# A change to a kernel

A Trainium2 kernel in Tile. Each change is traced through the code before it is run; then its result is given, and at the end why.

## The inputs

The reference program's inputs, by name, type and shape:

~~~text
x: float32 [1, 256, 512]
ctx_1024: float32 [1, 25088, 512]
L0_xattn_Wq: float32 [128, 512]
L0_xattn_bq: float32 [128]
L0_xattn_Wk: float32 [128, 512]
L0_xattn_bk: float32 [128]
L0_xattn_Wv: float32 [512, 512]
L0_xattn_bv: float32 [512]
L0_attn_W_kv_down: float32 [512, 128]
L0_attn_W_k_up: float32 [128, 512]
L0_attn_W_v_up: float32 [128, 512]
L0_attn_W_q: float32 [512, 512]
L0_attn_W_q_rope: float32 [512, 32]
L0_attn_W_k_rope: float32 [128, 32]
L0_attn_W_o: float32 [512, 512]
L0_ffn_gate_w: float32 [8, 512]
L0_ffn_wg: float32 [8, 512, 128]
L0_ffn_wu: float32 [8, 512, 128]
L0_ffn_wd: float32 [8, 128, 512]
~~~

## The kernel

This version passes the check below.

~~~python
import math
from contextlib import ExitStack
import numpy as np
import concourse.bass as bass
import concourse.tile as tile
from concourse import mybir
from concourse.masks import make_identity
from concourse._compat import with_exitstack
F32 = mybir.dt.float32
F32R = mybir.dt.float32r
BF16 = mybir.dt.bfloat16
AF = mybir.ActivationFunctionType
ALU = mybir.AluOpType
AX = mybir.AxisListType
PSUM = bass.MemoryType.PSUM
DRAM = bass.MemoryType.DRAM
P = 128
T = 256
D = 512
KD = D // P
NKEY = 25088
CK = 512
NCH = NKEY // CK
NT = CK // P
E = 8
NH = 16
LAG = 2
MASKED = -3.0e38
def in_order(tc):
    last = {}
    why = mybir.DependencyInfo(mybir.DependencyClass.NoSync, mybir.DependencyReason.DATA)
    for i in list(tc.nc.cur_bb.bb.instructions):
        if i.engine not in (mybir.EngineType.PE, mybir.EngineType.Activation, mybir.EngineType.DVE):
            continue
        if i.engine in last:
            tc.add_manual_dep(i, last[i.engine], why, reason="in_order")
        last[i.engine] = i.name
@with_exitstack
def body(ctx, tc, a, out, nch=NCH):
    nc = tc.nc
    mm = nc.tensor.matmul
    copy, vcopy, tt2 = nc.scalar.copy, nc.vector.tensor_copy, nc.vector.tensor_tensor
    sb = ctx.enter_context(tc.tile_pool(name="sb", bufs=1))
    psum = ctx.enter_context(tc.tile_pool(name="psum", bufs=1, space=PSUM))
    dram = ctx.enter_context(tc.tile_pool(name="dram", bufs=1, space=DRAM))
    def f(t):
        return t.bitcast(F32)
    def split(hi, lo, src):
        copy(hi, src)
        tt2(lo, src, f(hi), ALU.subtract)
    def mm3(ps, ahi, alo, bhi, blo, first, last):
        mm(ps, lhsT=ahi, rhs=bhi, start=first, stop=False)
        mm(ps, lhsT=ahi, rhs=blo, start=False, stop=False)
        mm(ps, lhsT=alo, rhs=bhi, start=False, stop=last)
    def pair(name, shape, tag=None, bufs=1):
        return [sb.tile(shape, F32R, tag=f"{tag or name}{i}", name=f"{name}_{i}", bufs=bufs) for i in range(2)]
    def bank(name):
        return psum.tile([P, D], F32, tag="b", name=name, bufs=6)
    def tmp(name):
        return sb.tile([P, D], F32, tag="tmp", name=name, bufs=2)
    def toks(t):
        return slice(t * P, (t + 1) * P)
    ident = sb.tile([P, P], F32, name="ident")
    make_identity(nc, ident)
    half = sb.tile([P, 1], F32, name="half")
    nc.gpsimd.memset(half, -0.5)
    ones = sb.tile([P, 1], F32, name="ones")
    nc.gpsimd.memset(ones, 1.0)
    x_sb = [sb.tile([P, D], F32, tag=f"x{t}", name=f"x_sb{t}") for t in range(2)]
    bq = sb.tile([P, 1], F32, name="bq")
    bk = sb.tile([P, 1], F32, name="bk")
    bv = sb.tile([P, D], F32, name="bv")
    rows = sb.tile([P, 2], F32, name="rows")
    zacc = sb.tile([P, 2, T], F32, name="zacc")
    nc.vector.memset(zacc, 0.0)
    wv = pair("wv", [P, KD * D], "wvo")
    plain = {"wkvd": D, "wqr": 4 * 64, "wkr": 64, "wku": D, "wvu": D, "wq2": KD * D, "gate": KD * E}
    pw = {n: sb.tile([P, w], F32, name=n) for n, w in plain.items()}
    trig = sb.tile([64, T], F32, name="trig")
    spill = {n: dram.tile([P, 2 * w], F32, name=f"sp_{n}") for n, w in (("wo", KD * D), ("gu", E * 2 * D), ("dn", E * D))}
    todo = [("wv", at, None, at) for at in range(0, KD * D, D)]
    todo += [("gu", at, 2 * D, at // (2 * D) * 4 * D + at % (2 * D)) for at in range(0, E * 2 * D, D)]
    todo += [("dn", at, D, 2 * at) for at in range(0, E * D, D)]
    todo += [("wo", at, KD * D, at) for at in range(0, KD * D, D)]
    mask = sb.tile([P, P], F32, name="mask")
    nc.gpsimd.memset(mask, 0.0)
    nc.gpsimd.affine_select(out=mask, in_=mask, compare_op=ALU.is_ge, fill=MASKED, base=0, pattern=[[-1, P]],
                            channel_multiplier=1)
    identr = sb.tile([P, P], F32R, name="identr")
    vcopy(identr, ident)
    iota8 = sb.tile([P, E], F32, name="iota8")
    nc.gpsimd.iota(iota8, pattern=[[1, E]], base=-E, channel_multiplier=0, allow_small_or_imprecise_dtypes=True)
    def layernorm(xn, x, tag):
        s6 = sb.tile([P, nc.vector.BN_STATS_DIM], F32, tag="s6", name=f"s6{tag}", bufs=2)
        mv = sb.tile([P, 2], F32, tag="mv", name=f"mv{tag}", bufs=2)
        rs = sb.tile([P, 1], F32, tag="rs", name=f"rs{tag}", bufs=2)
        nc.vector.bn_stats(s6, x)
        nc.vector.bn_aggr(mv, s6)
        nc.vector.tensor_scalar(rs, mv[:, 1:2], 1e-5, None, ALU.add)
        nc.gpsimd.tensor_tensor(rs, rs, half, ALU.pow)
        nc.vector.tensor_scalar(xn, x, mv[:, 0:1], rs, ALU.subtract, ALU.mult)
    def transposed(ps, src):
        for j in range(KD):
            nc.tensor.transpose(ps[:, toks(j)], src[:, toks(j)], ident)
        return ps.rearrange("p (j t) -> p j t", j=KD)
    rT, rN, sT, sN, kp, zz = {}, {}, {}, {}, {}, {}
    def load_T(c, cut=1):
        rT[c] = sb.tile([P, KD, CK], F32, tag="rT", name=f"rT{c}", bufs=2)
        for j in range(0, KD, KD // cut):
            s = slice(j, j + KD // cut)
            nc.sync.dma_start(rT[c][:, s, :], a["ctxT"][c, :, s, :])
    def load_N(c):
        rN[c] = sb.tile([P, NT, D], F32, tag="rN", name=f"rN{c}", bufs=2)
        nc.sync.dma_start(rN[c], a["ctxN"][c])
    def split_T(c, cut=1):
        sT[c] = [sb.tile([P, KD, CK], F32R, tag=f"T{i}", name=f"T{i}_{c}", bufs=2 - i) for i in range(2)]
        r = rT.pop(c)
        for j in range(0, KD, KD // cut):
            s = slice(j, j + KD // cut)
            split(sT[c][0][:, s, :], sT[c][1][:, s, :], r[:, s, :])
    def split_N(c):
        sN[c] = pair(f"N{c}", [P, NT, D], "N", 2)
        split(*sN[c], rN.pop(c))
    def kp_mm(c):
        th, tl = sT.pop(c)
        kp[c] = ps = bank(f"kp_ps{c}")
        for j in range(KD):
            mm3(ps, wk[0][:, toks(j)], wk[1][:, toks(j)], th[:, j, :], tl[:, j, :], j == 0, j == KD - 1)
    def kp_out(c):
        ps, kp[c] = kp[c], pair(f"kp{c}", [P, CK], "kp", 2)
        nc.scalar.activation(kp[c][0], ps, AF.Identity, bias=bk)
        nc.vector.scalar_tensor_tensor(kp[c][1], ps, bk, f(kp[c][0]), ALU.add, ALU.subtract)
    def scores(c, p):
        ps = bank(f"sc{c}_{p}").rearrange("p (i t) -> p i t", i=2)
        for i in range(2):
            t = toks(2 * p + i)
            mm3(ps[:, i, :], kp[c][0][:, t], kp[c][1][:, t], qp[0], qp[1], True, True)
        z = sb.tile([P, 2, T], F32, tag="z", name=f"z{c}_{p}", bufs=2)
        nc.scalar.activation(z, ps, AF.Sigmoid, scale=1.0 / math.sqrt(128.0))
        zz[c, p] = pair(f"z{c}_{p}", [P, 2, T], "z", 2 * LAG)
        tt2(zacc, zacc, z, ALU.add)
        split(*zz[c, p], z)
    def av(c, t, q):
        zh, zl = zz[c, t // 2]
        nh, nl = sN[c]
        mm3(acc[q], zh[:, t % 2, toks(q)], zl[:, t % 2, toks(q)], nh[:, t, :], nl[:, t, :],
            c == 0 and t == 0, c == nch - 1 and t == NT - 1)
    def prepare(n):
        for _ in range(min(n, len(todo))):
            name, at, apart, to = todo.pop(0)
            r = sb.tile([P, D], F32, tag="wr", name=f"r_{name}{at}", bufs=2)
            nc.sync.dma_start(r, a[name][:, at:at + D])
            if name == "wv":
                split(wv[0][:, at:at + D], wv[1][:, at:at + D], r)
                continue
            hl = pair(f"w_{name}{at}", [P, D], "w", 2)
            split(*hl, r)
            for i in range(2):
                nc.sync.dma_start(spill[name][:, to + i * apart:to + i * apart + D], f(hl[i]))
    def load_split(n, tag):
        r = sb.tile([P, D], F32, tag="wr", name=f"{n}_r", bufs=2)
        nc.sync.dma_start(r, a[n])
        return r, pair(n, [P, D], tag)
    for t in range(2):
        nc.sync.dma_start(x_sb[t], a["x"][:, t, :])
    wk_r, wk = load_split("wk", "wk")
    load_T(0, 4)
    wq_r, wq = load_split("wq", "at")
    nc.sync.dma_start(bq, a["bq"])
    nc.sync.dma_start(bk, a["bk"])
    load_N(0)
    load_T(1)
    load_N(1)
    nc.sync.dma_start(bv, a["bv"])
    acc = [psum.tile([P, D], F32, tag=f"acc{q}", name=f"acc{q}") for q in range(2)]
    xh, xl = pair("xa", [P, KD, T], "oh")
    xn = [tmp(f"xa{tt}") for tt in range(2)]
    for tt in range(2):
        layernorm(xn[tt], x_sb[tt], f"a{tt}")
    split(*wk, wk_r)
    split_T(0, 4)
    kp_mm(0)
    for tt in range(2):
        split(xh[:, :, toks(tt)], xl[:, :, toks(tt)], transposed(bank(f"xa_ps{tt}"), xn[tt]))
    split(*wq, wq_r)
    qp = pair("qp", [P, T])
    ps = bank("qp_ps")[:, :T]
    for j in range(KD):
        mm3(ps, wq[0][:, toks(j)], wq[1][:, toks(j)], xh[:, j, :], xl[:, j, :], j == 0, j == KD - 1)
    nc.scalar.activation(qp[0], ps, AF.Identity, bias=bq)
    nc.vector.scalar_tensor_tensor(qp[1], ps, bq, f(qp[0]), ALU.add, ALU.subtract)
    kp_out(0)
    split_N(0)
    scores(0, 0)
    scores(0, 1)
    split_T(1)
    per = -(-len(todo) // max(1, nch - 5))
    late = []
    for c in range(nch):
        nx = c + 1 < nch
        now = (0, 1) if c < nch - LAG else (0,)
        if c >= nch - LAG:
            late += [(c, t) for t in range(NT)]
        if c + 2 < nch:
            load_T(c + 2)
            load_N(c + 2)
        if nx:
            kp_mm(c + 1)
            split_N(c + 1)
            kp_out(c + 1)
        if c >= 2:
            prepare(per)
        if c + 2 < nch:
            split_T(c + 2)
        for t in range(NT):
            for q in now:
                av(c, t, q)
            if nx and t in (1, 2):
                scores(c + 1, t - 1)
        if c == 1:
            for n in plain:
                nc.sync.dma_start(pw[n], a[n])
            nc.sync.dma_start(trig, a["trig"])
    prepare(len(todo))
    zs = tmp("zs")[:, :T]
    tt2(zs, zacc[:, 0, :], zacc[:, 1, :], ALU.add)
    ps = bank("rows_ps")
    for tt in range(2):
        mm(ps[:, tt:tt + 1], lhsT=zs[:, toks(tt)], rhs=ones, start=True, stop=True)
    vcopy(rows, ps[:, 0:2])
    for tt in range(2):
        nc.vector.scalar_tensor_tensor(x_sb[tt], bv, rows[:, tt:tt + 1], x_sb[tt], ALU.mult, ALU.add)
    x1 = [sb.tile([P, D], F32, name=f"x1{t}") for t in range(2)]
    x2 = [None, None]
    xT = [sb.tile([P, KD, P], F32, tag=f"xT{t}", name=f"xT{t}") for t in range(2)]
    yT = [None, None]
    oh, ol = pair("o", [P, KD, T], "oh")
    xn = [None, None]
    kbd = [sb.tile([P, 2, 4, T], F32, tag="rT", name=f"kbd{i}", bufs=2) for i in range(2)]
    for i in range(2):
        nc.gpsimd.memset(kbd[i], 0.0)
    kr = sb.tile([32, T], F32, name="kr")
    rm = [pair(f"rm{tt}", [P, P * (tt + 1)]) for tt in range(2)]
    sums = sb.tile([P, 2, NH], F32, name="sums")
    gu, dn = [None] * E, [None] * E
    def load_gu(e, tag, bufs):
        gu[e] = sb.tile([P, 2, 2 * D], F32R, tag=tag, name=f"gu{e}", bufs=bufs)
        nc.sync.dma_start(f(gu[e]), spill["gu"][:, e * 4 * D:(e + 1) * 4 * D].rearrange("p (i w) -> p i w", i=2))
    def load_dn(e, tag, bufs):
        dn[e] = pair(f"dn{e}", [P, D], tag, bufs)
        for i in range(2):
            nc.sync.dma_start(f(dn[e][i]), spill["dn"][:, (2 * e + i) * D:(2 * e + i + 1) * D])
    for e, (tag, bufs) in enumerate((("T0", 2), ("T0", 2), ("T1", 1), ("rN", 2), ("rN", 2))):
        load_gu(e, tag, bufs)
    for e, tag in enumerate(("w", "w", "kp", "kp")):
        load_dn(e, tag, 2)
    def O1(tt):
        o = tmp(f"o{tt}")
        copy(o, acc[tt])
        return o
    def O2(tt, o):
        split(oh[:, :, toks(tt)], ol[:, :, toks(tt)], transposed(bank(f"o_ps{tt}"), o))
    def V(tt):
        ps = bank(f"v_ps{tt}")
        for j in range(KD):
            w = slice(j * D, (j + 1) * D)
            mm3(ps, oh[:, j, toks(tt)], ol[:, j, toks(tt)], wv[0][:, w], wv[1][:, w], j == 0, j == KD - 1)
        tt2(x1[tt], ps, x_sb[tt], ALU.add)
        xn[tt] = tmp(f"xb{tt}")
        layernorm(xn[tt], x1[tt], f"b{tt}")
    def X(tt):
        copy(xT[tt], transposed(bank(f"xb_ps{tt}"), xn[tt]))
    def prod(ps, tt, w):
        for j in range(KD):
            mm(ps, lhsT=w(j), rhs=xT[tt][:, j, :], start=j == 0, stop=j == KD - 1)
    def rotated(n, dst, ps, tt):
        c = sb.tile([32, P], F32, tag="rc", name=f"rc{n}{tt}")
        s = sb.tile([32, P], F32, tag="rsn", name=f"rsn{n}{tt}")
        tt2(c, ps[0:32], trig[0:32, toks(tt)], ALU.mult)
        tt2(s, ps[32:64], trig[32:64, toks(tt)], ALU.mult)
        tt2(dst, c, s, ALU.add)
    ckv, qr = [None] * 2, [None] * 2
    def CKV(tt):
        ps = bank(f"ckv_ps{tt}")[:, 0:P]
        prod(ps, tt, lambda j: pw["wkvd"][:, toks(j)])
        ckv[tt] = sb.tile([P, P], F32, name=f"ckv{tt}")
        copy(ckv[tt], ps)
    def QR(tt):
        ps = bank(f"qr_ps{tt}")[0:64, 0:P]
        prod(ps, tt, lambda j: pw["wqr"][:, 64 * j:64 * (j + 1)])
        qr[tt] = sb.tile([32, P], F32, name=f"qr{tt}")
        rotated("q", qr[tt], ps, tt)
    def KR(tt):
        ps = bank(f"kr_ps{tt}")[0:64, 0:P]
        mm(ps, lhsT=pw["wkr"], rhs=ckv[tt], start=True, stop=True)
        rotated("k", kr[:, toks(tt)], ps, tt)
    def K(tt):
        ps = bank(f"k_ps{tt}").rearrange("p (h g t) -> p h g t", h=2, g=2)
        for g in range(KD):
            mm(ps[:, g // 2, g % 2, :], lhsT=pw["wku"][:, toks(g)], rhs=ckv[tt], start=True, stop=True)
        for h in range(2):
            for j in range(4):
                r = slice(32 * j, 32 * j + 32)
                (copy if j % 2 else vcopy)(kbd[h][r, :, j, toks(tt)], ps[r, h])
    def VS(tt):
        ps = bank(f"vs_ps{tt}")
        mm(ps, lhsT=ckv[tt], rhs=pw["wvu"], start=True, stop=True)
        copy(vs[:, tt, :], ps)
    qps = [None, None]
    def Q(tt, g):
        if g == 0:
            qps[tt] = bank(f"q_ps{tt}").rearrange("p (g t) -> p g t", g=KD)
        prod(qps[tt][:, g, :], tt, lambda j: pw["wq2"][:, j * D + g * P:j * D + (g + 1) * P])
        if g % 2:
            copy(qs[:, tt, g - 1:g + 1, :], qps[tt][:, g - 1:g + 1, :])
    def RM(tt):
        nk = P * (tt + 1)
        ps = bank(f"rm_ps{tt}")[:, :nk]
        mm(ps, lhsT=qr[tt], rhs=kr[:, :nk], start=True, stop=True)
        r = tmp(f"rm{tt}")[:, :nk]
        tt2(r[:, tt * P:], ps[:, tt * P:], mask, ALU.add)
        if tt:
            vcopy(r[:, :P], ps[:, :P])
        split(*rm[tt], r)
    pv = [None, None]
    pr, pt = {}, {}
    def heads(tt, u):
        return (u, 0, 4) if tt == 0 else (u // 2, 2 * (u % 2), 2)
    def S(tt, u):
        g, h0, n = heads(tt, u)
        nk = P * (tt + 1)
        p3 = bank(f"s{tt}_{u}").rearrange("p (h k) -> p h k", h=n)
        mm(p3, lhsT=qs[:, tt, g, :], rhs=kbd[g // 2][:, g % 2, h0:h0 + n, :nk], start=True, stop=False)
        for i in range(2):
            mm(p3, lhsT=identr, rhs=rm[tt][i][:, None, :].broadcast_to([P, n, nk]), start=False, stop=i == 1)
        mx = sb.tile([P, 4], F32, tag="mx", name=f"mx{tt}_{u}", bufs=4)
        nc.vector.tensor_reduce(mx[:, :n], p3, AX.X, ALU.max)
        nc.vector.tensor_scalar(mx[:, :n], mx[:, :n], -0.125, None, ALU.mult)
        pr[tt, u] = sb.tile([P, D], F32, tag="wr", name=f"pr{tt}_{u}", bufs=2).rearrange("p (h k) -> p h k", h=n)
        for i in range(n):
            h = 4 * g + h0 + i
            nc.scalar.activation(pr[tt, u][:, i, :], p3[:, i, :], AF.Exp, bias=mx[:, i:i + 1], scale=0.125,
                                 accum_out=sums[:, tt, h:h + 1])
    def PT(tt, u):
        n = heads(tt, u)[2]
        ps = bank(f"pt{tt}_{u}")
        for i in range(n):
            for kt in range(tt + 1):
                nc.tensor.transpose(ps[:, toks(i * (tt + 1) + kt)], pr[tt, u][:, i, toks(kt)], ident)
        pt[tt, u] = sb.tile([P, D], F32, tag="z", name=f"pt{tt}_{u}", bufs=2)
        vcopy(pt[tt, u], ps)
    def PV(tt, u):
        g, h0, n = heads(tt, u)
        if u == 0:
            pv[tt] = psum.tile([P, KD, P], F32, tag=f"acc{tt}", name=f"pv{tt}")
        for i in range(n):
            r = slice(32 * (h0 + i), 32 * (h0 + i + 1))
            for kt in range(tt + 1):
                mm(pv[tt][r, g, :], lhsT=vs[:, kt, g * P + r.start:g * P + r.stop],
                   rhs=pt[tt, u][:, toks(i * (tt + 1) + kt)], start=kt == 0, stop=kt == tt)
    rT2, att = [None] * 2, [None] * 2
    def R(tt):
        r = sb.tile([P, NH], F32, tag="r", name=f"r{tt}")
        nc.vector.reciprocal(r, sums[:, tt, :])
        rx = tmp(f"rx{tt}")
        vcopy(rx.rearrange("p (h d) -> p h d", h=NH), r[:, :, None].broadcast_to([P, NH, 32]))
        ps = transposed(bank(f"r_ps{tt}"), rx)
        rT2[tt] = tmp(f"rT{tt}").rearrange("p (g t) -> p g t", g=KD)
        copy(rT2[tt], ps)
    def AT(tt):
        at = tmp(f"at{tt}").rearrange("p (g t) -> p g t", g=KD)
        tt2(at, pv[tt], rT2[tt], ALU.mult)
        att[tt] = [t.rearrange("p (g t) -> p g t", g=KD) for t in pair(f"at{tt}", [P, D], "at")]
        split(*att[tt], at)
    def WO(tt):
        ps = bank(f"wo_ps{tt}")
        for g in range(KD):
            w = slice(g * D, (g + 1) * D)
            mm3(ps, att[tt][0][:, g, :], att[tt][1][:, g, :], wo[0][:, w], wo[1][:, w], g == 0, g == KD - 1)
        x2[tt] = sb.tile([P, D], F32, tag=f"x{tt}", name=f"x2{tt}")
        tt2(x2[tt], ps, x1[tt], ALU.add)
        xn[tt] = tmp(f"xc{tt}")
        layernorm(xn[tt], x2[tt], f"c{tt}")
    def Y(tt):
        ps = transposed(bank(f"xc_ps{tt}"), xn[tt])
        split(yhl[0][:, :, toks(tt)], yhl[1][:, :, toks(tt)], ps)
        yT[tt] = sb.tile([P, KD, P], F32, tag=f"xT{tt}", name=f"yT{tt}")
        copy(yT[tt], ps)
    hot = [None, None]
    def LG(tt):
        ps = bank(f"lg_ps{tt}")[:, 0:E]
        for j in range(KD):
            mm(ps, lhsT=yT[tt][:, j, :], rhs=pw["gate"][:, j * E:(j + 1) * E], start=j == 0, stop=j == KD - 1)
        lg = sb.tile([P, E], F32, tag="lg", name=f"lg{tt}")
        m1 = sb.tile([P, 1], F32, tag="m1", name=f"m1{tt}")
        vcopy(lg, ps)
        nc.vector.tensor_reduce(m1, lg, AX.X, ALU.max)
        nc.vector.scalar_tensor_tensor(lg, lg, m1, iota8, ALU.is_ge, ALU.mult)
        nc.vector.tensor_reduce(m1, lg, AX.X, ALU.min)
        hot[tt] = sb.tile([P, E], F32, name=f"hot{tt}")
        nc.vector.tensor_scalar(hot[tt], iota8, m1, None, ALU.is_equal)
    fo = [None, None]
    gps, inter = {}, {}
    def GU(tt, e, i):
        if i == 0:
            gps[tt, e] = bank(f"gu{tt}_{e}").rearrange("p (e w) -> p e w", e=2)
        w = gu[e + i]
        for j in range(KD):
            s = slice(2 * j * P, 2 * (j + 1) * P)
            mm3(gps[tt, e][:, i, :], yhl[0][:, j, toks(tt)], yhl[1][:, j, toks(tt)], w[:, 0, s], w[:, 1, s],
                j == 0, j == KD - 1)
        if i == 0:
            return
        p4 = gps[tt, e].rearrange("p e (i d) -> p e i d", i=2)
        b = e // 2 % 2
        r, q = ft[:, 0, b], ft[:, 1, b]
        nc.scalar.activation(r, p4[:, :, 0, :], AF.Relu)
        nc.vector.scalar_tensor_tensor(q, p4[:, :, 0, :], 0.0, f(r), ALU.max, ALU.mult)
        for k in range(2):
            nc.vector.scalar_tensor_tensor(q[:, k, :], p4[:, k, 1, :], hot[tt][:, e + k:e + k + 1], f(q[:, k, :]),
                                           ALU.mult, ALU.mult)
    def IT(tt, e):
        b = e // 2 % 2
        ps = bank(f"it{tt}_{e}")[:, :2 * P].rearrange("p (e t) -> p e t", e=2)
        for k in range(2):
            nc.tensor.transpose(ps[:, k, :], f(ft[:, 1, b, k, :]), ident)
        split(ft[:, 2, b], ft[:, 3, b], ps)
    def DN(tt, e):
        b = e // 2 % 2
        if e == 0:
            fo[tt] = psum.tile([P, D], F32, tag=f"acc{tt}", name=f"fo{tt}")
        for k in range(2):
            mm3(fo[tt], ft[:, 2, b, k, :], ft[:, 3, b, k, :], dn[e + k][0], dn[e + k][1], e + k == 0, e + k == E - 1)
    def OUT(tt):
        y = tmp(f"y{tt}")
        tt2(y, fo[tt], x2[tt], ALU.add)
        nc.sync.dma_start(out[toks(tt), :], y)
    def AV1(n):
        for _ in range(min(n, len(late))):
            av(*late.pop(0), 1)
    o0 = O1(0)
    AV1(1)
    O2(0, o0)
    AV1(2)
    V(0)
    AV1(5)
    X(0)
    AV1(len(late))
    o1 = O1(1)
    t = sb.tile([P, 4 * D], F32, tag="N0", name="qvs", bufs=2)
    qs = t[:, :2 * D].rearrange("p (i g t) -> p i g t", i=2, g=KD)
    vs = t[:, 2 * D:].rearrange("p (i d) -> p i d", i=2)
    for e, tag in ((5, "N0"), (6, "N1"), (7, "N1")):
        load_gu(e, tag, 2)
    for e in range(4, E):
        load_dn(e, "z", 2 * LAG)
    CKV(0)
    O2(1, o1)
    QR(0)
    KR(0)
    K(0)
    V(1)
    wo = pair("wo", [P, KD * D], "wvo")
    for i in range(2):
        nc.sync.dma_start(f(wo[i]), spill["wo"][:, i * KD * D:(i + 1) * KD * D])
    RM(0)
    VS(0)
    for g in range(KD):
        Q(0, g)
    S(0, 0)
    X(1)
    S(0, 1)
    CKV(1)
    PT(0, 0)
    QR(1)
    S(0, 2)
    PV(0, 0)
    KR(1)
    K(1)
    PT(0, 1)
    VS(1)
    S(0, 3)
    PV(0, 1)
    Q(1, 0)
    PT(0, 2)
    Q(1, 1)
    PV(0, 2)
    RM(1)
    PT(0, 3)
    Q(1, 2)
    PV(0, 3)
    R(0)
    Q(1, 3)
    ft = sb.tile([P, 4 * D], F32R, tag="wq2", name="ft").rearrange("p (n b e d) -> p n b e d", n=4, b=2, e=2)
    yhl = pair("y", [P, KD, T], "oh")
    AT(0)
    fill = {1: lambda: WO(0), 4: lambda: (Y(0), LG(0))}
    S(1, 0)
    for u in range(8):
        if u < 7:
            S(1, u + 1)
        PT(1, u)
        if u in fill:
            fill[u]()
        if u:
            PV(1, u - 1)
    GU(0, 0, 0)
    PV(1, 7)
    R(1)
    GU(0, 0, 1)
    AT(1)
    GU(0, 2, 0)
    IT(0, 0)
    GU(0, 2, 1)
    WO(1)
    DN(0, 0)
    GU(0, 4, 0)
    IT(0, 2)
    GU(0, 4, 1)
    DN(0, 2)
    Y(1)
    GU(0, 6, 0)
    IT(0, 4)
    GU(0, 6, 1)
    LG(1)
    DN(0, 4)
    GU(1, 0, 0)
    IT(0, 6)
    GU(1, 0, 1)
    DN(0, 6)
    OUT(0)
    for e in range(2, E, 2):
        GU(1, e, 0)
        IT(1, e - 2)
        GU(1, e, 1)
        DN(1, e - 2)
    IT(1, E - 2)
    DN(1, E - 2)
    OUT(1)
    in_order(tc)
def _layout(i):
    g = {k: np.asarray(v) for k, v in i.items()}
    def kblk(w):
        k, n = w.shape
        return np.ascontiguousarray(w.reshape(k // P, P, n).transpose(1, 0, 2)).reshape(P, -1)
    ctx = g["ctx_1024"][0]
    r = {}
    r["x"] = g["x"][0].reshape(2, P, D).transpose(1, 0, 2)
    r["ctxN"] = ctx.reshape(NCH, NT, P, D).transpose(0, 2, 1, 3)
    r["ctxT"] = ctx.reshape(NCH, CK, KD, P).transpose(0, 3, 2, 1)
    r["wq"] = kblk(g["L0_xattn_Wq"].T)
    r["wk"] = kblk(g["L0_xattn_Wk"].T)
    r["bq"] = g["L0_xattn_bq"].reshape(P, 1)
    r["bk"] = g["L0_xattn_bk"].reshape(P, 1)
    r["wv"] = kblk(g["L0_xattn_Wv"].T)
    r["bv"] = np.broadcast_to(g["L0_xattn_bv"][None, :], (P, D))
    r["wkvd"] = kblk(g["L0_attn_W_kv_down"])
    r["wku"] = g["L0_attn_W_k_up"]
    r["wvu"] = g["L0_attn_W_v_up"]
    def rope(w):
        sw = np.concatenate([w[:, 16:], w[:, :16]], 1)
        return np.concatenate([w, sw], 1)
    r["wkr"] = kblk(rope(g["L0_attn_W_k_rope"]))
    r["wqr"] = kblk(rope(g["L0_attn_W_q_rope"]))
    r["wq2"] = kblk(g["L0_attn_W_q"])
    r["wo"] = kblk(g["L0_attn_W_o"])
    r["gate"] = kblk(g["L0_ffn_gate_w"].T)
    w = np.stack([g["L0_ffn_wg"], g["L0_ffn_wu"]], 2).reshape(E, KD, P, 2 * P)
    r["gu"] = w.transpose(2, 0, 1, 3).reshape(P, -1)
    r["dn"] = g["L0_ffn_wd"].transpose(1, 0, 2).reshape(P, -1)
    f = np.float32(1.0) / np.float32(10000.0) ** (np.arange(0, 32, 2, dtype=np.float32) / np.float32(32))
    ang = np.outer(np.arange(T, dtype=np.float32), f)
    c, s = np.cos(ang).T, np.sin(ang).T
    r["trig"] = np.concatenate([c, c, -s, s], 0).astype(np.float32)
    return {k: np.ascontiguousarray(v) for k, v in r.items()}
def kernel(**inputs):
    import concourse.bacc as bacc
    from concourse.bass_utils import run_bass_kernel_spmd
    arrays = _layout(inputs)
    nc = bacc.Bacc("TRN2", target_bir_lowering=False, num_devices=1)
    a = {n: nc.dram_tensor(f"in_{n}", v.shape, F32, kind="ExternalInput").ap() for n, v in arrays.items()}
    out = nc.dram_tensor("out_x", (T, D), F32, kind="ExternalOutput").ap()
    with tile.TileContext(nc) as tc:
        body(tc, a, out)
    res = run_bass_kernel_spmd(nc, [{f"in_{n}": v for n, v in arrays.items()}], core_ids=[0])
    return np.asarray(res.results[0]["out_x"]).reshape(1, T, D)
~~~

## The check

Each version is built for the chip and then run in the instruction-level simulator with its race detector on. The run must end, and the outputs must be finite and agree with the reference within bounds. A version can fail by a data race, a semaphore race, a deadlock, NaN or inf, wrong values, a read of memory that it has not written, or a refusal by the build. The simulator fills memory that was never written with NaN and refuses most reads of bytes that still belong to an earlier tile. Tile gives a tile its slot at its first write; tiles of one tag take their slots in the order in which the code first writes them, while other ready work may be reordered; a deadlock over slots is found when the kernel is built.

## Change 1, to the kernel above

~~~diff
--- before.py
+++ after.py
@@ -91,14 +91,17 @@
     iota8 = sb.tile([P, E], F32, name="iota8")
     nc.gpsimd.iota(iota8, pattern=[[1, E]], base=-E, channel_multiplier=0, allow_small_or_imprecise_dtypes=True)
     def layernorm(xn, x, tag):
-        s6 = sb.tile([P, nc.vector.BN_STATS_DIM], F32, tag="s6", name=f"s6{tag}", bufs=2)
-        mv = sb.tile([P, 2], F32, tag="mv", name=f"mv{tag}", bufs=2)
-        rs = sb.tile([P, 1], F32, tag="rs", name=f"rs{tag}", bufs=2)
-        nc.vector.bn_stats(s6, x)
-        nc.vector.bn_aggr(mv, s6)
-        nc.vector.tensor_scalar(rs, mv[:, 1:2], 1e-5, None, ALU.add)
-        nc.gpsimd.tensor_tensor(rs, rs, half, ALU.pow)
-        nc.vector.tensor_scalar(xn, x, mv[:, 0:1], rs, ALU.subtract, ALU.mult)
+        n = range(len(x))
+        s6 = [sb.tile([P, nc.vector.BN_STATS_DIM], F32, tag="s6", name=f"s6{tag}{i}", bufs=2) for i in n]
+        mv = [sb.tile([P, 2], F32, tag="mv", name=f"mv{tag}{i}", bufs=2) for i in n]
+        rs = [sb.tile([P, 1], F32, tag="rs", name=f"rs{tag}{i}", bufs=2) for i in n]
+        for i in n:
+            nc.vector.bn_stats(s6[i], x[i])
+            nc.vector.bn_aggr(mv[i], s6[i])
+            nc.vector.tensor_scalar(rs[i], mv[i][:, 1:2], 1e-5, None, ALU.add)
+            nc.gpsimd.tensor_tensor(rs[i], rs[i], half, ALU.pow)
+        for i in n:
+            nc.vector.tensor_scalar(xn[i], x[i], mv[i][:, 0:1], rs[i], ALU.subtract, ALU.mult)
     def transposed(ps, src):
         for j in range(KD):
             nc.tensor.transpose(ps[:, toks(j)], src[:, toks(j)], ident)
@@ -161,39 +164,46 @@
         r = sb.tile([P, D], F32, tag="wr", name=f"{n}_r", bufs=2)
         nc.sync.dma_start(r, a[n])
         return r, pair(n, [P, D], tag)
+    wk_r, wk = load_split("wk", "wk")
     for t in range(2):
         nc.sync.dma_start(x_sb[t], a["x"][:, t, :])
-    wk_r, wk = load_split("wk", "wk")
+    wq_r, wq = load_split("wq", "at")
     load_T(0, 4)
-    wq_r, wq = load_split("wq", "at")
     nc.sync.dma_start(bq, a["bq"])
     nc.sync.dma_start(bk, a["bk"])
+    load_T(1, 2)
     load_N(0)
-    load_T(1)
     load_N(1)
     nc.sync.dma_start(bv, a["bv"])
     acc = [psum.tile([P, D], F32, tag=f"acc{q}", name=f"acc{q}") for q in range(2)]
     xh, xl = pair("xa", [P, KD, T], "oh")
     xn = [tmp(f"xa{tt}") for tt in range(2)]
-    for tt in range(2):
-        layernorm(xn[tt], x_sb[tt], f"a{tt}")
+    warm = sb.tile([P, 1], F32, name="warm")
+    nc.scalar.activation(warm, half, AF.Sigmoid)
     split(*wk, wk_r)
-    split_T(0, 4)
+    layernorm(xn, x_sb, "a")
+    split(*wq, wq_r)
+    sT[0] = [sb.tile([P, KD, CK], F32R, tag=f"T{i}", name=f"T{i}_0", bufs=2 - i) for i in range(2)]
+    r0 = rT.pop(0)
+    xps = [transposed(bank(f"xa_ps{tt}"), xn[tt]) for tt in range(2)]
+    for j in range(KD):
+        split(sT[0][0][:, j, :], sT[0][1][:, j, :], r0[:, j, :])
+        if j < 2:
+            split(xh[:, :, toks(j)], xl[:, :, toks(j)], xps[j])
     kp_mm(0)
-    for tt in range(2):
-        split(xh[:, :, toks(tt)], xl[:, :, toks(tt)], transposed(bank(f"xa_ps{tt}"), xn[tt]))
-    split(*wq, wq_r)
     qp = pair("qp", [P, T])
     ps = bank("qp_ps")[:, :T]
     for j in range(KD):
         mm3(ps, wq[0][:, toks(j)], wq[1][:, toks(j)], xh[:, j, :], xl[:, j, :], j == 0, j == KD - 1)
+    kp_out(0)
     nc.scalar.activation(qp[0], ps, AF.Identity, bias=bq)
     nc.vector.scalar_tensor_tensor(qp[1], ps, bq, f(qp[0]), ALU.add, ALU.subtract)
-    kp_out(0)
-    split_N(0)
     scores(0, 0)
     scores(0, 1)
-    split_T(1)
+    split_T(1, 2)
+    kp_mm(1)
+    split_N(0)
+    kp_out(1)
     per = -(-len(todo) // max(1, nch - 5))
     late = []
     for c in range(nch):
@@ -204,24 +214,28 @@
         if c + 2 < nch:
             load_T(c + 2)
             load_N(c + 2)
-        if nx:
+        if nx and c:
             kp_mm(c + 1)
             split_N(c + 1)
             kp_out(c + 1)
         if c >= 2:
             prepare(per)
-        if c + 2 < nch:
+        if c + 2 < nch and c:
             split_T(c + 2)
         for t in range(NT):
             for q in now:
                 av(c, t, q)
             if nx and t in (1, 2):
                 scores(c + 1, t - 1)
+        if c == 0:
+            split_N(1)
+            split_T(2)
         if c == 1:
             for n in plain:
                 nc.sync.dma_start(pw[n], a[n])
             nc.sync.dma_start(trig, a["trig"])
     prepare(len(todo))
+    nc.scalar.activation(warm, half, AF.Exp)
     zs = tmp("zs")[:, :T]
     tt2(zs, zacc[:, 0, :], zacc[:, 1, :], ALU.add)
     ps = bank("rows_ps")
@@ -265,9 +279,11 @@
         for j in range(KD):
             w = slice(j * D, (j + 1) * D)
             mm3(ps, oh[:, j, toks(tt)], ol[:, j, toks(tt)], wv[0][:, w], wv[1][:, w], j == 0, j == KD - 1)
+        return ps
+    def N1(tt, ps):
         tt2(x1[tt], ps, x_sb[tt], ALU.add)
         xn[tt] = tmp(f"xb{tt}")
-        layernorm(xn[tt], x1[tt], f"b{tt}")
+        layernorm([xn[tt]], [x1[tt]], f"b{tt}")
     def X(tt):
         copy(xT[tt], transposed(bank(f"xb_ps{tt}"), xn[tt]))
     def prod(ps, tt, w):
@@ -295,13 +311,13 @@
         mm(ps, lhsT=pw["wkr"], rhs=ckv[tt], start=True, stop=True)
         rotated("k", kr[:, toks(tt)], ps, tt)
     def K(tt):
-        ps = bank(f"k_ps{tt}").rearrange("p (h g t) -> p h g t", h=2, g=2)
-        for g in range(KD):
-            mm(ps[:, g // 2, g % 2, :], lhsT=pw["wku"][:, toks(g)], rhs=ckv[tt], start=True, stop=True)
         for h in range(2):
+            ps = bank(f"k_ps{tt}{h}")[:, :2 * P].rearrange("p (g t) -> p g t", g=2)
+            for g in range(2):
+                mm(ps[:, g, :], lhsT=pw["wku"][:, toks(2 * h + g)], rhs=ckv[tt], start=True, stop=True)
             for j in range(4):
                 r = slice(32 * j, 32 * j + 32)
-                (copy if j % 2 else vcopy)(kbd[h][r, :, j, toks(tt)], ps[r, h])
+                (vcopy if h else copy)(kbd[h][r, :, j, toks(tt)], ps[r])
     def VS(tt):
         ps = bank(f"vs_ps{tt}")
         mm(ps, lhsT=ckv[tt], rhs=pw["wvu"], start=True, stop=True)
@@ -311,8 +327,8 @@
         if g == 0:
             qps[tt] = bank(f"q_ps{tt}").rearrange("p (g t) -> p g t", g=KD)
         prod(qps[tt][:, g, :], tt, lambda j: pw["wq2"][:, j * D + g * P:j * D + (g + 1) * P])
-        if g % 2:
-            copy(qs[:, tt, g - 1:g + 1, :], qps[tt][:, g - 1:g + 1, :])
+        if g == KD - 1:
+            copy(qs[:, tt], qps[tt])
     def RM(tt):
         nk = P * (tt + 1)
         ps = bank(f"rm_ps{tt}")[:, :nk]
@@ -380,7 +396,7 @@
         x2[tt] = sb.tile([P, D], F32, tag=f"x{tt}", name=f"x2{tt}")
         tt2(x2[tt], ps, x1[tt], ALU.add)
         xn[tt] = tmp(f"xc{tt}")
-        layernorm(xn[tt], x2[tt], f"c{tt}")
+        layernorm([xn[tt]], [x2[tt]], f"c{tt}")
     def Y(tt):
         ps = transposed(bank(f"xc_ps{tt}"), xn[tt])
         split(yhl[0][:, :, toks(tt)], yhl[1][:, :, toks(tt)], ps)
@@ -425,11 +441,11 @@
         for k in range(2):
             nc.tensor.transpose(ps[:, k, :], f(ft[:, 1, b, k, :]), ident)
         split(ft[:, 2, b], ft[:, 3, b], ps)
-    def DN(tt, e):
+    def DN(tt, e, k=None):
         b = e // 2 % 2
         if e == 0:
             fo[tt] = psum.tile([P, D], F32, tag=f"acc{tt}", name=f"fo{tt}")
-        for k in range(2):
+        for k in (range(2) if k is None else (k,)):
             mm3(fo[tt], ft[:, 2, b, k, :], ft[:, 3, b, k, :], dn[e + k][0], dn[e + k][1], e + k == 0, e + k == E - 1)
     def OUT(tt):
         y = tmp(f"y{tt}")
@@ -442,7 +458,7 @@
     AV1(1)
     O2(0, o0)
     AV1(2)
-    V(0)
+    N1(0, V(0))
     AV1(5)
     X(0)
     AV1(len(late))
@@ -459,55 +475,62 @@
     QR(0)
     KR(0)
     K(0)
-    V(1)
+    VS(0)
+    v1 = V(1)
     wo = pair("wo", [P, KD * D], "wvo")
     for i in range(2):
         nc.sync.dma_start(f(wo[i]), spill["wo"][:, i * KD * D:(i + 1) * KD * D])
     RM(0)
-    VS(0)
+    N1(1, v1)
     for g in range(KD):
         Q(0, g)
+    X(1)
     S(0, 0)
-    X(1)
+    CKV(1)
     S(0, 1)
-    CKV(1)
+    QR(1)
     PT(0, 0)
-    QR(1)
     S(0, 2)
+    KR(1)
     PV(0, 0)
-    KR(1)
     K(1)
     PT(0, 1)
-    VS(1)
     S(0, 3)
     PV(0, 1)
+    VS(1)
+    PT(0, 2)
     Q(1, 0)
-    PT(0, 2)
-    Q(1, 1)
     PV(0, 2)
     RM(1)
+    Q(1, 1)
     PT(0, 3)
     Q(1, 2)
     PV(0, 3)
+    Q(1, 3)
     R(0)
-    Q(1, 3)
     ft = sb.tile([P, 4 * D], F32R, tag="wq2", name="ft").rearrange("p (n b e d) -> p n b e d", n=4, b=2, e=2)
     yhl = pair("y", [P, KD, T], "oh")
     AT(0)
-    fill = {1: lambda: WO(0), 4: lambda: (Y(0), LG(0))}
     S(1, 0)
+    S(1, 1)
     for u in range(8):
-        if u < 7:
-            S(1, u + 1)
+        if u < 6:
+            S(1, u + 2)
         PT(1, u)
-        if u in fill:
-            fill[u]()
+        if u == 1:
+            WO(0)
+        if u == 4:
+            Y(0)
+        if u == 6:
+            LG(0)
+        if u == 6:
+            GU(0, 0, 0)
+        if u == 7:
+            R(1)
         if u:
             PV(1, u - 1)
-    GU(0, 0, 0)
+    GU(0, 0, 1)
     PV(1, 7)
-    R(1)
-    GU(0, 0, 1)
     AT(1)
     GU(0, 2, 0)
     IT(0, 0)
@@ -533,8 +556,11 @@
         GU(1, e, 0)
         IT(1, e - 2)
         GU(1, e, 1)
-        DN(1, e - 2)
+        DN(1, e - 2, 0)
+        if e < E - 2:
+            DN(1, e - 2, 1)
     IT(1, E - 2)
+    DN(1, E - 4, 1)
     DN(1, E - 2)
     OUT(1)
     in_order(tc)
~~~

### Trace

1. Hunks in order:
- `layernorm` takes lists. Tags s6, mv, rs (2 slots each).
- Prologue: `wk_r` loads first and `load_T(1, 2)` is cut. New [P,1] tile `warm`. `layernorm(xn, x_sb, "a")` covers both tiles. The `sT[0]` split interleaves with `xh/xl`. `kp_mm(1)` and `kp_out(1)` move ahead of the loop.
- Loop: chunk 0 skips those calls, and `split_N(1)`, `split_T(2)` end it.
- `warm` is written again with Exp.
- `V` divides into `V` and `N1`.
- `K` uses two banks; `Q` copies once.
- `DN` gains `k`.
- The tail is reordered: S runs two units ahead, and R(1) and GU(0,0,0) move into the loop.

2. Space. Large SBUF tags:
- ident 512, x 4096, bv 2048, zacc 2048, wvo 16384, plain 15744, trig 1024, mask and identr 1024: 42880.
- rT, rN, T0 at 16384 each, T1 8192, N 32768: 132992.
- kp 8192, z 4096, z0/z1 16384, wr 4096, w 8192, wk 4096, at 4096, oh 8192, qp 2048, tmp 4096: 196480.
- x1 4096, xT 4096, kr 1024, rm 3072, sums 128, rc/rsn 1024, ckv 1024, qr 1024: 211968.
- Small tiles rounded to 32 bytes come to about 704: 212672. `warm` makes 212704 against about 212,800 (the Trainium skill's SBUF page leaves about 208 KiB). It fits by about 100 bytes. PSUM stays at 6 + 2 banks.

3. Layernorm. For i = 0, 1 the statistics fill two slots of each tag; the second loop reads both. Each `rs[i]` is written by VectorE, then by GpSimd, then read as a pointer scalar, all SBUF fp32. Single-entry calls pass `[xn[tt]], [x1[tt]]`, and n = 1 indexes correctly.

4. Prologue. Do the new splits read written data? `r0 = rT.pop(0)` comes from `load_T(0, 4)`. `xps[j]` has four transposes from `xn[j]`. Each `xh/xl` subtraction has one PSUM input and one SBUF input, as VectorE allows. `kp_mm(0)` follows all four j splits; the qp matmuls follow both x splits. T1 has one slot: `split_T(1, 2)` waits for the kp_mm(0) matmuls, already earlier on TensorE. No circle forms.

5. Loop by hand.
- c=0: rN2 takes rN0's slot after `split_N(0)`. av(0,..) reads sN[0]. scores(1,0) and scores(1,1) read kp[1] from `kp_out(1)`. Afterwards `split_N(1)` and `split_T(2)` run; T1_2 waits for kp_mm(1), already issued.
- c=1: `load_N(3)` needs rN1, consumed by `split_N(1)`. kp_mm(2) pops sT[2]. N2 takes N0's slot after av(0,..).
- c=24: kp_mm(25) pops what c=23 split, as before the change.
- c=47: kp_mm(48) pops what c=46 split; c=48 computes nothing ahead.

Every chunk is split and multiplied once.

6. `warm` reads `half`, which GpSimd memset wrote. Nobody reads `warm`; its two writes share ScalarE and a tracked tile. Exp(-0.5) is finite.

7. `K`: each h writes `ps[:, g, :]` from `toks(2 * h + g)`, the same blocks as g//2, g%2 before. `ps[r]` is [32,2,128], as is its destination. The engines now read separate banks. `copy(qs[:, tt], qps[tt])` moves [P,4,128] after g = 3, before S(0,0) and S(1,0).

8. tmp, two slots: o1, rm0, xb1, rm1, rx0, rT0, at0, xc0, rx1, rT1, at1. rm0 dies at its split before xb1 is needed by X(1). xc0 dies in Y(0) at u=4, before R(1) at u=7. R(1) reads `sums`, complete since S(1,7) was issued at u=5. at1 needs only rx1 gone. VS(0), now before V(1), writes `vs` before PV(0,0). `wo` reaches wv's slots after V(1).

9. wr, two slots, with S two ahead. At u=0, pr(1,0) and pr(1,1) are live and exp(1,2) on ScalarE waits for PT(1,0), later in the code. Does PT(1,0) wait on exp(1,2)? TensorE issues the S(1,2) matmuls, then the transposes, which need exp(1,0) and a bank. Live banks are at most s1_0, s1_1, s1_2 and pt1_0, plus leftovers released by earlier ScalarE or VectorE work. No edge returns. At u=5, exp(1,7) waits for PT(1,5) likewise. mx holds three of four slots. pt(1,u+1) needs PV(1,u-1), issued in trip u. The gu0_0 bank stays open across pt1_7 and r_ps1, within six.

10. `DN` with k. At e=2 the code calls `DN(1, 0, 0)` then `DN(1, 0, 1)`. Both meet `if e == 0:`, so `fo[tt] = psum.tile(...)` runs twice. The first tile receives three matmuls, the first with start=True; the second tile's first matmul has start=False. Tag acc1 has one slot, so both tiles name the same 2 KiB bank. The Trainium skill's PSUM page says the bits belong to physical PSUM and that a matmul without `first_mm` adds where the bit is set. The bits were set by expert 0's matmuls, and nothing writes that bank in between: PV(1,7) and AT(1) are over. The arithmetic is therefore expert 0 + expert 1, and OUT(1) reads the second tile with the full sum. The release of the first tile waits for its own matmuls, all earlier on TensorE.

11. Is that accumulation a refused read? The matmul names the tile only as its output, yet it adds to bytes written under the earlier tile. If the simulator counts the addition as a read, this is stale data of another tile. The printed lines do not decide that. No ordinary input operand reads the old tile, and later reads follow writes over the whole [P,D] through the new one.

12. Final DN order: e=6 does k=0 of expert pair 4, then IT(1,6) writes ft half b=1, DN(1,4,1) reads b=0, and DN(1,6) ends with stop. pair 4's half is untouched, since GU(1,6) uses b=1. Each expert is added once.

13. Weighing. Slots, banks, space and values close. The riskiest access is the second `fo[1]` tile, which continues a sum begun under the first; same slot, same bank and set bits give the right value. What remains is an ownership refusal at that accumulation. The forecast is a narrow pass, with a stale-tile read as the alternative.

Verdict before the run: it passes the check (chance of passing: 56 in 100).

### Result

The version read memory that it had not written, or went out of bounds.

~~~text
RuntimeError: Attempt to read data for psum tensor fo1_5312 (id: 223) accessed memory that's potentially conflicting with
  - fo1_5308 (line 447, id: 222)
~~~

## Trying a fix

Steps 10 and 11 found this. The reader `fo1_5312` (id 223) is the tile made by `DN(1, 0, 1)`; `fo1_5308` (line 447, id 222) is that of `DN(1, 0, 0)`. The accumulating matmul counts as a read. The repair must create `fo[tt]` once per `tt`.

~~~diff
--- before.py
+++ after.py
@@ -444,5 +444,5 @@
     def DN(tt, e, k=None):
         b = e // 2 % 2
-        if e == 0:
+        if fo[tt] is None:
             fo[tt] = psum.tile([P, D], F32, tag=f"acc{tt}", name=f"fo{tt}")
         for k in (range(2) if k is None else (k,)):
~~~

All 24 matmuls of the second half now name one tile: the first has `start=True`, the last `stop=True`, and `OUT(1)` reads it. `DN(0, 0)` still creates its tile. No slot or bank is added. The deferred `DN(1, E - 4, 1)` reads half 0 of `ft`, while pair 6 uses half 1. The remaining risk is a later fault that the early stop hid in the last `DN` calls, which looks small. Chance of passing: 94 in 100.

The patched version passed the check.

The run confirms that one `fo[1]` tile for the whole sum passes the check; the patched version was not run on a chip. The patch cures the ownership fault, leaves flags, bank and order as they were, and gives up nothing of the change. "Steps 10 and 11 found this" is too strong: step 11 left open whether the addition is a read. The loop could instead call `DN(1, 0)` unsplit at e=2.

## Why change 1 failed

The deciding rules are the stated check, which refuses most reads of an earlier tile's bytes, and the Trainium skill's PSUM page, under which a matmul without `first_mm` adds where the bit is set. In the passing kernel one `DN(1, 0)` call ran both k after a single allocation.

On a chip (not run) the values should be right: same bank, bits set by expert 0, nothing written between, and TensorE's matmuls complete in program order. Only the checker objects.

The trace in hindsight. Step 10 found both allocations, the single slot and the start=False matmul. Step 11 then asked the right question and left it open: "The printed lines do not decide that." They do not say outright that an accumulation counts as a read, but they lean that way. The stated check refuses most reads of bytes that still belong to an earlier tile, and an accumulating matmul whose bits are set needs the old sum, as step 10 had itself shown. Step 11 set against this "No ordinary input operand reads the old tile", which is true but does not show that an accumulation through the output operand is no read.

Its other support, "later reads follow writes over the whole [P,D] through the new one", does not help either, since the first of those writes is itself the accumulation. Step 13 rightly drew only the value from "same slot, same bank and set bits" and named the ownership refusal as what remained; its error was to forecast a narrow pass all the same.

The space sums of step 2 and the DN order of step 12 recount correctly, and the patched version passed with both unchanged.

To carry over. When a change splits a PSUM accumulation over several calls, run the allocation guard for each call: a second tile in the same slot whose first matmul has start=False, with the bits still set, reads the earlier tile's bytes, which the simulator refuses even where the bank and the sum are the same.
